# A change to a kernel

A Trainium2 kernel in raw Bass. Each change is traced through the code before it is run; then its result is given, and at the end why.

## The inputs

The reference program's inputs, by name, type and shape:

~~~text
x: float32 [128, 64, 128]
ctx_1024: float32 [128, 64, 128]
mask_BxSxS2_bf0: bool [128, 64, 64]
L0_attn_Wq: float32 [128, 128]
L0_attn_bq: float32 [128]
L0_attn_Wk: float32 [128, 128]
L0_attn_bk: float32 [128]
L0_attn_Wv: float32 [128, 128]
L0_attn_bv: float32 [128]
L0_attn_Wo: float32 [128, 128]
L0_attn_bo: float32 [128]
L0_xattn_Wq: float32 [128, 128]
L0_xattn_Wk: float32 [128, 128]
L0_xattn_Wv: float32 [128, 128]
L0_xattn_Wo: float32 [128, 128]
L0_ffn_W1: float32 [8, 512, 128]
L0_ffn_W2: float32 [8, 128, 512]
L0_ffn_Wr: float32 [8, 128]
~~~

## The kernel

This version passes the check below. Parts that the changes do not touch are left out, as marked.

~~~python
import numpy as np
import concourse.bass as bass
from concourse import mybir
from contextlib import ExitStack
F32, F16, BF16, U8, U32, I32 = (mybir.dt.float32, mybir.dt.float16, mybir.dt.bfloat16, mybir.dt.uint8, mybir.dt.uint32, mybir.dt.int32)
ACT = mybir.ActivationFunctionType
ALU = mybir.AluOpType
AX = mybir.AxisListType
B, S, D = 128, 64, 128
TOK = B * S
P = 128
NT = TOK // P
GT = 4
GTOK = GT * P
G = NT // GT
GB = GTOK // S
HB = GB // 2
E, DFF, FC = 8, 512, 4
# ... lines 19 to 21 left out
IWS = 1.0 / WS
BIG = float(2.0 ** 100)
PAIRS = [(a, b) for a in range(E) for b in range(a + 1, E)]
# ... lines 25 to 31 stand in the diff
RW = ROW // 2
SEG = 16
NX = 24 + P + 3 * NP + 2 + NJ
class Layer:
    def __init__(self, name, heads, cross, w):
        self.name, self.cross = name, cross
        self.dk = D // heads
        self.quads = heads // 4
        self.nh = self.quads * 2
# ... lines 41 to 47 left out
SELF = Layer("self", 8, False, (0, 1, 2, 3))
CROSS = Layer("cross", 16, True, (4, 5, 6, 7))
def wait(eng, sem, value):
    if isinstance(value, int) and value <= 0:
        return
    eng.wait_ge(sem, value)
def wait_apart(eng, sem, value, reached, count):
    value = value if isinstance(value, int) else eng.to_reg(value)
    eng.wait_ge(reached, count)
    wait(eng, sem, value)
# ... lines 58 to 61 left out
def program(nc, x, ctx_in, mask, wstack, biases, w12, wr, const, out):
    ctx = ExitStack()
    with ctx:
        def sb(name, shape, dt):
            return ctx.enter_context(nc.sbuf_tensor(name, shape, dt))
        def sem(name):
            return ctx.enter_context(nc.semaphore(name))
        X = sb("X", [P, NT, D], F32)
        ident = sb("ident", [P, P], F32)
        cst = sb("cst", [P, NX], F32)
        Wf = sb("Wf", [P, 8, D], F32)
# ... lines 73 to 77 left out
        bfull = sb("bfull", [P, 4 * D], F32)
# ... lines 79 to 83 left out
        ones2 = sb("ones2", [P, GTOK], F16)
# ... lines 85 to 103 left out
        for la in (SELF, CROSS):
            vz[la.name] = [sb(f"vz_{la.name}{i}", [P, 2, GT * la.quads, 2, 2, la.dk + 1], F32) for i in range(2)]
        pr2 = sb("pr2", [P, 1024], F32)
# ... lines 107 to 113 stand in the diff
        xs2 = sb("xs2", [P, 2 * GT, D], F32)
        xs = [xs2[:, i * GT:(i + 1) * GT, :] for i in range(2)]
        z = sb("z", [P, GT, D], F32)
        st = sb("st", [P, GT, 6], F32)
# ... lines 118 to 125 left out
        token = rows_out[:, :, D + 2:RW]
        tri = sb("tri", [P, P], F16)
        ident16 = sb("ident16", [P, P], F16)
# ... lines 129 to 141 stand in the diff
        pos = sb("pos", [P, NT], U32)
        place = sb("place", [P, NJ + 1], BF16)
        lot = sb("lot", [P, 2], BF16)
# ... lines 145 to 162 left out
        sh = [qkh, xth2]
        sl = [qkl, xtl2]
        xt = [q[:].rearrange("p (c r) -> p c r", c=2) for q in cth + ctl]
# ... lines 166 to 179 stand in the diff
            sem(n) for n in "pool_ready prep wh_done w_scaled w_high w_low w_split".split())
        var_eps = sem("var_eps")
        ld_c = [sem("ld_c0"), sem("ld_c1")]
        ld_m = [sem("ld_m0"), sem("ld_m1")]
# ... lines 184 to 191 stand in the diff
        ld_t = [sem(f"ld_t{n}") for n in range(4)]
        ld_r = [sem(f"ld_r{n}") for n in range(2)]
        ld_i = [sem(f"ld_i{n}") for n in range(2)]
        put = [[sem(f"put{i}{n}") for n in range(4)] for i in range(2)]
# ... lines 196 to 211 left out
                body(g, g % 2, min(2, G - 1 - g), g // 2)
        def tiles_of(h):
            return bass.ds(h * GT, GT)
# ... lines 215 to 221 stand in the diff
            return vz[la.name][i][S * jp:S * jp + S, b2_, :, jp, :, 0:la.dk]
        @block.sync
        def _(sp):
            sp.dma_start(ident[:], const[:, 0:P]).then_inc(ld_w, 16)
            sp.dma_start(cst[:], const[:, P:P + NX]).then_inc(ld_w, 16)
            sp.dma_start(Wf[:], wstack.rearrange("w p d -> p w d")).then_inc(ld_w, 16)
            sp.dma_start(Wrf[:], wr).then_inc(ld_w, 16)
            sp.dma_start(bfull[0:1, :], biases).then_inc(ld_w, 16)
            sp.dma_start(bfull[1:2, :], biases).then_inc(ld_w, 16)
            for g in range(2):
                sp.dma_start(X[:, g * GT:(g + 1) * GT, :], x_v[g]).then_inc(ld_x[g], 16)
            with sp.Fori(1, G // 2) as j:
                for i in range(2):
                    wait_apart(sp, ld_x[i], 16 * j, ld_x[i], 16)
                    sp.dma_start(X[:, bass.ds((2 * j + i) * GT, GT), :], x_v[bass.ds(2 * j + i, 1)].rearrange("o p t d -> p (o t) d")).then_inc(ld_x[i], 16)
# ... lines 237 to 239 left out
            sp.dma_start(xd.rearrange("(p r) c -> p r c", p=P), blank[:].unsqueeze(1).to_broadcast([P, NTILE, RW])).then_inc(cleared, 16)
            for g in range(2):
                sp.dma_start(cin[g][:], c_v[g]).then_inc(ld_c[g], 16)
                for c in range(2):
                    sp.dma_start(mraw[g][S * c:S * c + S], m_v[g]).then_inc(ld_m[g], 16)
# ... lines 245 to 248 left out
            sc = sems["cross"]
            with sp.Fori(1, G // 2) as j:
                for i in range(2):
# ... lines 252 to 254 left out
                    for c in range(2):
                        sp.dma_start(mraw[i][S * c:S * c + S], m_v[bass.ds(2 * j + i, 1)].rearrange("o q b k -> q (o b) k")).then_inc(ld_m[i], 16)
# ... lines 257 to 291 left out
        def _(pool):
# ... lines 293 to 300 left out
            for la in (SELF, CROSS):
                for v in vz[la.name]:
                    for jp in range(2):
                        for par in range(2):
                            nc.gpsimd.memset(v[S * jp:S * jp + S, par, :, jp, :, la.dk:la.dk + 1], WS).then_inc(pool_ready, 1)
            def stage(g, i, done, transposed):
                if not isinstance(g, int) or g >= 2:
                    wait_apart(pool, transposed, g - 1, pool_ready, POOL_READY)
                nc.gpsimd.tensor_copy(xs[i][:], X[:, bass.ds(g * GT, GT), :]).then_inc(done, 1)
            def inv_std(g, stats_done, before, done):
                wait_apart(pool, stats_done, g + 1, pool_ready, POOL_READY)
                nc.gpsimd.tensor_scalar(ve[:], mv[:, :, 1], EPS, None, ALU.add).then_inc(var_eps, 1)
                pool.wait_ge(var_eps, before + g + 1)
                nc.gpsimd.tensor_tensor(rstd[:], ve[:], mhalf[:], ALU.pow).then_inc(done, 1)
            def convert(g, i):
                wait_apart(pool, ld_m[i], 16 * (g - i) + 32, pool_ready, POOL_READY)
                if not isinstance(g, int) or g >= 2:
                    wait_apart(pool, sems["cross"]["s"], (g - 1) * CROSS.nh, pool_ready, POOL_READY)
                nc.gpsimd.tensor_copy(mbf[i][:], mraw[i][:]).then_inc(mask_done, 1)
            def split(g, i):
                high, low = (whl.rearrange("p (c h d) -> p c h d", h=2, d=P)[:, :, n, :] for n in range(2))
                src = piece[i].rearrange("p (c d) -> p c d", d=P)
                wait_apart(pool, ld_piece[i], 8 * (g - i) + 16, pool_ready, POOL_READY)
                nc.gpsimd.tensor_scalar(src, src, WS, None, ALU.mult).then_inc(w_scaled, 1)
                wait_apart(pool, w_scaled, g + 1, pool_ready, POOL_READY)
                nc.gpsimd.tensor_copy(high, src).then_inc(w_high, 1)
                wait_apart(pool, w_high, g + 1, pool_ready, POOL_READY)
                nc.gpsimd.tensor_tensor(low, src, high, ALU.subtract).then_inc(w_low, 1)
                wait_apart(pool, w_low, g + 1, pool_ready, POOL_READY)
                nc.gpsimd.tensor_copy(W12[:, bass.ds(g * 2 * PIECE, 2 * PIECE)], whl).then_inc(w_split, 1)
            def low_rows(h):
                wait_apart(pool, r_hr, h + 1, pool_ready, POOL_READY)
                nc.gpsimd.tensor_tensor(xhl[:, tiles_of(h), D:2 * D], X[:, tiles_of(h), :], xhl[:, tiles_of(h), 0:D], ALU.subtract).then_inc(r_lr, 1)
            def running(p):
                wait_apart(pool, r_m, p + 1, pool_ready, POOL_READY)
                for t in range(PT):
                    tile = M16[:, tiles_of_pair(p), :][:, t, :]
                    if t:
                        wait_apart(pool, r_s, PT * p + t, pool_ready, POOL_READY)
                        nc.gpsimd.tensor_tensor(S16[:, t, :], S16[:, t - 1, :], tile, ALU.add).then_inc(r_s, 1)
                    elif first_group(p):
                        nc.gpsimd.tensor_copy(S16[:, 0, :], tile).then_inc(r_s, 1)
                    else:
                        wait_apart(pool, r_rank, p, pool_ready, POOL_READY)
                        nc.gpsimd.tensor_tensor(S16[:, 0, :], S16[:, PT - 1, :], tile, ALU.add).then_inc(r_s, 1)
            def send(tiles):
                for t in tiles:
                    if t % SEG == 0 and t >= 2 * SEG:
                        pool.wait_ge(sent[t // SEG - 2], 16 * SEG)
                    nc.gpsimd.indirect_dma_start(out=xd, out_offset=bass.IndirectOffsetOnAxis(ap=pos[:, t:t + 1], axis=0),
                                                 in_=rows_out[:, t, :], in_offset=None).then_inc(sent[t // SEG], 16)
            def attention(la, before, next_opening):
                s = sems[la.name]
                def ahead(g, i):
# ... lines 355 to 371 stand in the diff
                        ahead(g + 2, i)
                    if late:
                        send(SENT_BEFORE[g])
                    if not la.cross and follow == 0:
# ... lines 376 to 383 stand in the diff
                    if late:
                        send(SENT_AFTER[g])
                    if route and i == 1:
                        running(p - 1)
                    if not la.cross:
# ... lines 389 to 394 stand in the diff
            next_opening, next_groups = attention(CROSS, G, None)
            opening, groups = attention(SELF, 0, next_opening)
            opening()
            groups()
# ... lines 399 to 409 stand in the diff
            def give(j, i, more):
                inv_std(j, f_mv, 2 * G, f_rs)
                wait_apart(pool, f_rs, j + 1, pool_ready, POOL_READY)
                nc.gpsimd.tensor_tensor(nmr[:], mneg[:], rstd[:], ALU.mult).then_inc(f_nm, 1)
# ... lines 414 to 434 left out
        def _(pe):
# ... lines 436 to 440 left out
            def attention(la):
                s = sems[la.name]
                us = units(la)
                W = 4 * (la.dk + 1)
                def XT(g, i):
                    pe.wait_ge(s["xs"], g + 1)
                    wait(pe, s["vh"], g)
                    if la.cross:
                        wait(pe, r_xl, g - 3)
# ... lines 450 to 452 left out
                def CT(g, i):
                    pe.wait_ge(ld_c[i], 8 * (g - i) + 16)
                    wait(pe, s["klo"], g)
                    wait(pe, s["zz"], g - 2)
# ... lines 457 to 467 left out
                def Kp(g, i):
# ... lines 469 to 471 left out
                    else:
                        wait(pe, s["zz"], g - 2)
                        proj(M1[:], la.wk, (xth[i][:], xtl[i][:]), 1, s["k"])
                def Vp(g, i):
                    pe.wait_ge(s["ql"], g + 1)
                    src = (cth[i], ctl[i]) if la.cross else (xth[i], xtl[i])
# ... lines 478 to 483 left out
                def scores(g, u, i):
                    n = g * la.nh + u
                    quad, half = us[u]
                    qc, kc = la.classes(quad)
                    wait(pe, s["ex"], n - 1)
# ... lines 489 to 504 left out
                def less_max(g, u):
                    pe.wait_ge(s["mx"], g * la.nh + u + 1)
                    nc.tensor.matmul(SC[u % 2][:].rearrange("p (r k) -> p r k", k=S), negI[:],
                                     mx[u % 2][:].unsqueeze(2).to_broadcast([P, 8, S]),
                                     start=False, stop=True, skip_group_check=True).then_inc(s["inj"], 1)
                def flip(g, u, i):
                    n = g * la.nh + u
                    pe.wait_ge(s["ex"], n + 1)
                    wait(pe, s["ph"], n - 1)
                    for b in range(HB):
                        m = nc.tensor.transpose(TB[u % 2][:, b * P:(b + 1) * P], pr[u % 2][:, b * P:(b + 1) * P], ident[:])
                    m.then_inc(s["t"], 1)
                def values(g, u, i, early=None):
# ... lines 518 to 524 stand in the diff
                        pe.wait_ge(s["vh"], g + 1)
                    for b in range(HB):
# ... lines 527 to 536 stand in the diff
                    m.then_inc(s["at"], 1)
                def O(g, i):
                    pe.wait_ge(s["al"], g + 1)
                    for t in range(GT):
                        c = slice(t * P, (t + 1) * P)
                        m = three(M1[:, c], (ath[:, c], atl[:, c]), (Wh[:, la.wo, :], Wl[:, la.wo, :]), stop=la.cross)
                        if not la.cross:
                            m = nc.tensor.matmul(M1[:, c], ones2[:, 0:P], b2[:, 3 * D:4 * D], start=False, stop=True)
                    m.then_inc(s["o"], 1)
                def RT(h, vh):
                    pe.wait_ge(s["fin"], h + 1)
                    pe.wait_ge(s["vh"], vh)
                    wait(pe, r_xl, h)
# ... lines 550 to 552 left out
                    else:
                        pe.wait_ge(r_lr, h + 1)
                        for t in range(GT):
                            for n in range(2):
                                half = xhl[:, bass.ds(h * GT + t, 1), n * D:(n + 1) * D].rearrange("p o d -> p (o d)")
                                m = nc.tensor.matmul(M0[:, t * P:(t + 1) * P], half, ident16[:], start=n == 0, stop=n == 1)
                    m.then_inc(r_xt, 1)
                def logits(h, dst):
                    pe.wait_ge(r_xl, h + 1)
                    for t in range(GT):
# ... lines 563 to 575 stand in the diff
                    route = la.cross and not (isinstance(g, int) and g < 2)
                    ranked = la.cross and i == 0 and not (isinstance(g, int) and g < 4)
# ... lines 578 to 586 stand in the diff
                            values(g - 1, la.nh - 1, 1 - i)
                        if u + 1 < la.nh:
                            less_max(g, u + 1)
                        elif follow:
# ... lines 591 to 631 left out
                def last_values():
                    values(G - 1, la.nh - 1, 1)
                def last_out():
# ... lines 635 to 648 stand in the diff
            opening(None, None)
            groups()
            opening, groups, closing = attention(CROSS)
            opening(*last)
            groups()
            closing()
            pe.wait_ge(r_lot, 1)
            nc.tensor.matmul(bank[0][0:1, 0:NJ], lot[:, 0:1], place[:, 0:NJ], start=True, stop=True).then_inc(r_word, 1)
# ... lines 657 to 697 left out
            def turn(j, half, word, last):
                base = offsets(word, 0)
                for k in range(4):
                    i, q, follow = 4 * j + k, 4 * half + k, not (last and k == 3)
                    if k == 3 and follow:
                        word = carried()
                    if follow:
                        ahead = offsets(word, (k + 1) % 4)
# ... lines 706 to 717 left out
            first = offsets(word, 0)
# ... lines 719 to 727 left out
        def _(act):
            act.wait_ge(ld_w, 96)
            nc.scalar.activation(Wh[:], Wf[:], ACT.Copy, scale=WS).then_inc(wh_done, 1)
            def attention(la):
# ... lines 732 to 744 left out
                def classes(g, i, part):
                    act.wait_ge(s["qh"], g + 1)
                    act.wait_ge(s["kh"], g + 1)
                    for c in part:
                        src, dst, c = (qh, qzh[i], c) if c < 4 else (kh, kz[la.name][0][i], c - 4)
# ... lines 750 to 760 left out
                def ex(g, u):
                    act.wait_ge(s["inj"], g * la.nh + u + 1)
                    nc.scalar.activation(pr[u % 2][:], SC[u % 2][:], ACT.Exp).then_inc(s["ex"], 1)
                def ph(g, u):
                    act.wait_ge(s["t"], g * la.nh + u + 1)
                    nc.scalar.activation(pt[u % 2][:], TB[u % 2][:], ACT.Copy).then_inc(s["ph"], 1)
                def ah(g):
                    act.wait_ge(s["at"], g + 1)
                    nc.scalar.activation(ath[:], M1[:], ACT.Copy).then_inc(s["ah"], 1)
                def high_rows(h):
                    act.wait_ge(s["fin"], h + 1)
                    nc.scalar.activation(xhl[:, tiles_of(h), 0:D], X[:, tiles_of(h), :], ACT.Copy).then_inc(r_hr, 1)
                def rh(h):
                    act.wait_ge(r_xt, h + 1)
# ... lines 775 to 786 stand in the diff
                            ex(g, u + 1)
                        elif follow:
                            ex(g + 1, 0)
                        if follow:
# ... lines 791 to 826 left out
                def last_out():
                    ah(G - 1)
# ... lines 829 to 837 left out
            opening, groups, last_out = attention(SELF)
# ... lines 839 to 873 left out
        def _(dve):
            links = [0]
            def link(ins):
                links[0] += 1
                ins.then_inc(prep, 1)
                dve.wait_ge(prep, links[0])
# ... lines 880 to 895 left out
            def attention(la):
                s = sems[la.name]
                us = units(la)
                W = 4 * (la.dk + 1)
                def low(dst, psum, high, scale, done):
                    nc.vector.scalar_tensor_tensor(out=dst, in0=psum, scalar=scale, in1=high, op0=ALU.mult, op1=ALU.subtract).then_inc(done, 1)
                def xl(g, i):
                    dve.wait_ge(s["xh"], g + 1)
                    nc.vector.tensor_tensor(xtl[i][:], M0[:], xth[i][:], ALU.subtract).then_inc(s["xl"], 1)
                def cl(g, i):
                    dve.wait_ge(s["ch"], g + 1)
                    nc.vector.tensor_tensor(ctl[i][:], M1[:], cth[i][:], ALU.subtract).then_inc(s["cl"], 1)
# ... lines 908 to 912 left out
                def classes(g, i, part):
                    dve.wait_ge(s["ql"], g + 1)
                    dve.wait_ge(s["klo"], g + 1)
                    for c in part:
                        src, dst, c = (ql, qzl[i], c) if c < 4 else (kl, kz[la.name][1][i], c - 4)
# ... lines 918 to 922 left out
                def top(g, u):
                    n = g * la.nh + u
# ... lines 925 to 943 stand in the diff
                    dve.wait_ge(s["ah"], g + 1)
                    nc.vector.tensor_tensor(atl[:], M1[:], ath[:], ALU.subtract).then_inc(s["al"], 1)
                def xg(g):
                    return X[:, bass.ds(g * GT, GT), :]
                def stats(g):
                    dve.wait_ge(s["o"], g + 1)
                    nc.vector.scalar_tensor_tensor(out=z[:], in0=M1[:].rearrange("p (t d) -> p t d", t=GT), scalar=IWS, in1=xg(g),
                                                   op0=ALU.mult, op1=ALU.add).then_inc(s["zz"], 1)
# ... lines 952 to 955 left out
                def rl(h):
                    dve.wait_ge(r_xh, h + 1)
                    nc.vector.tensor_tensor(rtl, M0[:], rth, ALU.subtract).then_inc(r_xl, 1)
                def body(g, i, follow, p):
# ... lines 960 to 981 stand in the diff
                            top(g + 1, u + 2 - la.nh)
                        if follow:
                            if u == slot(la, "QK"):
                                qkl(g + 1, 1 - i)
                        if u == slot(la, "AT") and not first:
# ... lines 987 to 999 stand in the diff
                        if follow >= 2:
                            if u == slot(la, "XT"):
                                xl(g + 2, i)
                            if la.cross and u == slot(la, "CT"):
# ... lines 1004 to 1010 stand in the diff
                def opening(last):
                    of_q, *of_k = la.class_slots.values()
# ... lines 1013 to 1029 left out
                    top(0, 1)
                    if la.cross:
                        last["finish"]()
# ... lines 1033 to 1044 stand in the diff
                    keep(G - 1, 1, NPAIR - 1, last_lg[1])
                    select(NPAIR - 1)
# ... lines 1047 to 1053 stand in the diff
                    place_rows(1, 1)
                    words()
                return opening, lambda: over_groups(la, dve, body), closing if la.cross else last
# ... lines 1057 to 1064 left out
            def layer_norm(rs_sem, g, dst, done):
                dve.wait_ge(rs_sem, g + 1)
                for t in range(GT):
                    m = nc.vector.tensor_scalar(dst[:, t, :], z[:, t, :], mv[:, t, 0:1], rstd[:, t:t + 1], ALU.subtract, ALU.mult)
                m.then_inc(done, 1)
            low_index = cst[:, 16:24].unsqueeze(1).to_broadcast([P, PT, E])
# ... lines 1071 to 1079 stand in the diff
                steps_done = [0]
                def then(ins, last=False):
                    steps_done[0] += 1
                    if last:
                        ins.then_inc(r_m, 1)
                    else:
                        ins.then_inc(r_pick, 1)
                        dve.wait_ge(r_pick, PICKS * p + steps_done[0])
                dve.wait_ge(r_keep, 2 * p + 2)
# ... lines 1089 to 1106 left out
            def running_on(p):
                dve.wait_ge(r_m, p + 1)
                dve.wait_ge(r_rank, p)
                for t in range(PT):
                    if t:
                        dve.wait_ge(r_s, PT * p + t)
                    nc.vector.tensor_tensor(S16[:, t, :], S16[:, (t - 1) % PT, :], M16[:, PT * p + t, :], ALU.add).then_inc(r_s, 1)
            def keep(h, i, p, src):
                dve.wait_ge(r_lg, h + 1)
                wait(dve, r_m, p)
                nc.vector.tensor_copy(LG[:, i * GT:(i + 1) * GT, :], by_expert(src)).then_inc(r_keep, 1)
            def of_class(p, src):
# ... lines 1119 to 1125 stand in the diff
                nc.vector.tensor_reduce(ranks[:, tiles_of_pair(p)], product, AX.X, ALU.add).then_inc(r_r, 1)
            def gates_of(c):
                dve.wait_ge(r_ex, c + 1)
                ts = chunk(c)
# ... lines 1130 to 1136 left out
                link(nc.vector.tensor_tensor(gates[:, ts, 0], g0, d, ALU.add))
                link(nc.vector.tensor_tensor(gates[:, ts, 1], g1, d, ALU.subtract))
            def capacity(c):
# ... lines 1140 to 1153 stand in the diff
                ts = slice(chunk(c).start + part * n, chunk(c).start + (part + 1) * n)
                def wide(v):
                    return v.unsqueeze(1).to_broadcast([P, n, NP])
# ... lines 1157 to 1159 left out
                else:
                    link(nc.vector.tensor_tensor(f, ranks[:, ts].unsqueeze(2).to_broadcast([P, n, NP]), wide(room), ALU.is_ge))
                    link(nc.vector.tensor_tensor(f, f, wide(more), ALU.mult))
                    link(nc.vector.tensor_tensor(f, f, wide(start), ALU.add))
                    link(nc.vector.tensor_tensor(f, f, M16[:, ts, :], ALU.mult))
# ... lines 1165 to 1173 stand in the diff
            nc.vector.memset(ones_c, 1.0).then_inc(r_r, 1)
            opening, groups, last = attention(SELF)
            opening(None)
# ... lines 1177 to 1181 left out
            def low(i, q):
                dve.wait_ge(f_s, i + 1)
                nc.vector.tensor_tensor(sl[q % 2][:], s32[q % 2], sh[q % 2][:], ALU.subtract).then_inc(f_sl, 1)
            def mix(i, q, e):
# ... lines 1186 to 1189 left out
                z4, add = zr[q // 4][:, q % 4, :], (zr if e else xa)[q // 4][:, q % 4, :]
                nc.vector.scalar_tensor_tensor(out=z4, in0=bank[4 + q % 4][:, e * P:(e + 1) * P], scalar=row_gate[q // 4][:, q % 4, e:e + 1],
                                               in1=add, op0=ALU.mult, op1=ALU.add).then_inc(f_z if e else f_a, 1)
# ... lines 1193 to 1195 left out
            def moments(j):
# ... lines 1197 to 1203 left out
                nc.vector.tensor_scalar(mneg[:], mv[:, :, 0], -1.0, None, ALU.mult).then_inc(f_mv, 1)
# ... lines 1205 to 1229 left out
            mix(NTILE - 1, 3, 1)
            spread(NTILE - 1, 3)
            moments(NJ - 1)
# ... lines 1233 to 1242 stand in the diff
           L0_attn_bo, L0_xattn_Wq, L0_xattn_Wk, L0_xattn_Wv, L0_xattn_Wo, L0_ffn_W1, L0_ffn_W2, L0_ffn_Wr):
    import concourse.bacc as bacc
    from concourse.bass_utils import run_bass_kernel_spmd
# ... lines 1246 to 1252 left out
    const = np.zeros((P, P + NX), np.float32)
    const[:, 0:P] = np.eye(P)
    for la in (SELF, CROSS):
        head = np.arange(P) // la.dk
        quad, pair, second = head // 4, head % 4 // 2, head % 2
# ... lines 1258 to 1260 left out
    const[:, P + 16:P + 24] = np.arange(E) - E
    const[:, P + 24:2 * P + 24] = np.triu(np.ones((P, P)), 1) - 1
    o = 2 * P + 24
# ... lines 1264 to 1271 stand in the diff
    arrays = {
        "x": np.asarray(x), "ctx_in": np.asarray(ctx_1024), "mask": np.asarray(mask_BxSxS2_bf0),
        "wstack": wstack, "biases": biases,
# ... lines 1275 to 1280 left out
    for name, a in arrays.items():
        feeds[f"{name}_dram"] = np.ascontiguousarray(a)
        args.append(nc.dram_tensor(f"{name}_dram", a.shape, mybir.dt.from_np(a.dtype), kind="ExternalInput").ap())
    args.append(nc.dram_tensor("out_dram", (B, S, D), F32, kind="ExternalOutput").ap())
    program(nc, *args)
    return run_bass_kernel_spmd(nc, [feeds], core_ids=[0]).results[0]["out_dram"]
~~~

## The check

Each version is built for the chip and then run in the instruction-level simulator with its race detector on. The run must end, and the outputs must be finite and agree with the reference within bounds. A version can fail by a data race, a semaphore race, a deadlock, NaN or inf, wrong values, a read of memory that it has not written, or a refusal by the build. The simulator fills memory that was never written with NaN and refuses most reads of bytes that still belong to an earlier tile.

## Change 1, to the kernel above

~~~diff
--- before.py
+++ after.py
@@ -25,7 +25,7 @@
 NP = len(PAIRS)
 NTILE = 4 * ((TOK // P + NP - 1 + 3) // 4)
 NJ = NTILE // 4
-GA = 10
+CHUNKS = (0, 10, 16)
 PT = 2 * GT
 NPAIR = G // 2
 ROW = 2 * D + 8
@@ -107,7 +107,7 @@
         pr = [pr2[:, i * 512:(i + 1) * 512] for i in range(2)]
         pt = [sb(f"pt{i}", [P, 512], F32) for i in range(2)]
         mx = [sb(f"mx{i}", [P, 8], BF16) for i in range(2)]
-        rc = [sb(f"rc{i}", [P, HB, 4], F32) for i in range(2)]
+        rc = [sb(f"rc{i}", [P, GB, 4], F32) for i in range(2)]
         at = [sb(f"at{i}", [P, GT, D], F32) for i in range(2)]
         ath = sb("ath", [P, GTOK], F16)
         atl = sb("atl", [P, GTOK], F16)
@@ -129,13 +129,13 @@
         vz_flat = [v[:].rearrange("p a n b c e -> p (a n b c e)") for v in vz["self"]]
         M16 = vz_flat[0].bitcast(F16)[:, 0:NP * NT].rearrange("p (t c) -> p t c", c=NP)
         rth, rtl = (vz_flat[1].bitcast(F16)[:, n * GTOK:(n + 1) * GTOK] for n in range(2))
-        found = vz_flat[1][:, GTOK:GTOK + 2 * GA * NP].rearrange("p (t c) -> p t c", c=NP)
+        found = vz_flat[1][:, GTOK:GTOK + 20 * NP].rearrange("p (t c) -> p t c", c=NP)
         S16 = blow[:].bitcast(F16)[:, 0:PT * NP].rearrange("p (t c) -> p t c", c=NP)
         product = blow[:, PT * NP // 2:PT * NP // 2 + PT * NP].rearrange("p (t c) -> p t c", c=NP)
         left, same = (bfull[:, n * PT * E:(n + 1) * PT * E].rearrange("p (t e) -> p t e", e=E) for n in range(2))
-        best, first, next_best, second, lesser, both, key = (bfull[:, 380 + PT * n:380 + PT * (n + 1)] for n in range(7))
-        LG = bfull[:, 440:440 + PT * E].rearrange("p (t e) -> p t e", e=E)
-        tab = bfull[:, 2 * PT * E:2 * PT * E + 9 * NP].rearrange("p (n c) -> p n c", c=NP)
+        best, first, next_best, second, lesser, both, key = (bfull[:, 440 + PT * n:440 + PT * (n + 1)] for n in range(7))
+        LG = Wf[:].rearrange("p w d -> p (w d)")[:, 10 * NT:10 * NT + PT * E].rearrange("p (t e) -> p t e", e=E)
+        tab = bfull[:, 2 * PT * E:2 * PT * E + 11 * NP].rearrange("p (n c) -> p n c", c=NP)
         gap, turned, ranks, odds, share, gate0, gate1, shift, base = (
             Wf[:].rearrange("p w d -> p (w d)")[:, n * NT:(n + 1) * NT] for n in range(9))
         blocks = Wf[:].rearrange("p w d -> p (w d)")[:, 9 * NT:9 * NT + NP].bitcast(I32)
@@ -166,14 +166,14 @@
         psum = ctx.enter_context(nc.psum_tensor("psum", [P, 8 * 512], F32))
         bank = [psum[:, i * 512:(i + 1) * 512] for i in range(8)]
         SC, TB, PVB, M0, M1 = bank[0:2], bank[2:4], bank[4:6], bank[6], bank[7]
-        lead = PVB[1][:, 144:]
+        lead = [PVB[1][:, 288:], PVB[0][:, 288:]]
         last_lg, last_rk = SC, TB
         def by_expert(v):
             return v[:, 0:GT * E].rearrange("p (t e) -> p t e", e=E)
         def by_class(v):
             return v[:, 0:PT * NP].rearrange("p (t c) -> p t c", c=NP)
         def totals(v):
-            return v[:, PT * NP:PT * NP + NP]
+            return v[:, 0:NP]
         ld_x = [sem("ld_x0"), sem("ld_x1")]
         ld_w, ld_piece = sem("ld_w"), [sem("ld_piece0"), sem("ld_piece1")]
         pool_ready, prep, wh_done, w_scaled, w_high, w_low, w_split = (
@@ -184,8 +184,8 @@
         mask_done = sem("mask_done")
         NAMES = ("xs xt xh xl ct ch cl q qh ql k kh klo kl kz v vh s mx inj ex t ph pv rc nm at ah al o zz st mv rs fin").split()
         sems = {la.name: {n: sem(f"{la.name}_{n}") for n in NAMES} for la in (SELF, CROSS)}
-        r_xt, r_xh, r_xl, r_lg, r_hr, r_lr, r_pick, r_m, r_s, r_rank, r_r, r_prod, r_keep, r_ex, r_pos, r_lot, r_word, r_tab, r_id, cleared = (sem(n) for n in (
-            "r_xt r_xh r_xl r_lg r_hr r_lr r_pick r_m r_s r_rank r_r r_prod r_keep r_ex r_pos r_lot r_word r_tab r_id cleared".split()))
+        r_xt, r_xh, r_xl, r_lg, r_hr, r_lr, r_pick, r_m, r_s, r_rank, r_r, r_prod, r_keep, r_ex, r_pos, r_lot, r_word, r_tab, r_id, r_count, cleared = (sem(n) for n in (
+            "r_xt r_xh r_xl r_lg r_hr r_lr r_pick r_m r_s r_rank r_r r_prod r_keep r_ex r_pos r_lot r_word r_tab r_id r_count cleared".split()))
         sent = [sem(f"sent{n}") for n in range(NT // SEG)]
         f_h, f_si, f_s, f_sl, f_y, f_xs, f_a, f_z, f_st, f_ag, f_mv, f_rs, f_nm, f_fin = (sem(n) for n in (
             "f_h f_si f_s f_sl f_y f_xs f_a f_z f_st f_ag f_mv f_rs f_nm f_fin".split()))
@@ -215,7 +215,8 @@
         def tiles_of_pair(p):
             return bass.ds(p * PT, PT)
         def chunk(c):
-            return slice(0, GA * GT) if c == 0 else slice(GA * GT, NT)
+            return slice(CHUNKS[c] * GT, CHUNKS[c + 1] * GT)
+        first_tables = CHUNKS[1] + 2
         def vsrc(la, b2_, jp):
             return M0[S * b2_:S * b2_ + S, :].rearrange("p (n j c d) -> p n j c d", j=2, c=2, d=la.dk)[:, :, jp]
         def vdst(la, i, b2_, jp):
@@ -355,17 +356,17 @@
                     if not la.cross:
                         wait_apart(pool, ld_x[i], 8 * (g - i) + 16, pool_ready, POOL_READY)
                     stage(g, i, s["xs"], s["xt"])
-                    if la.cross:
-                        convert(g, i)
                 def opening():
                     if la.cross:
                         pool.wait_ge(sems["self"]["xt"], G)
                         pool.wait_ge(sems["self"]["fin"], 2)
-                    ahead(0, 0)
-                    ahead(1, 1)
+                    for g in range(2):
+                        ahead(g, g)
+                        if la.cross:
+                            convert(g, g)
                 def body(g, i, follow, p):
                     route = la.cross and not (isinstance(g, int) and g < 2)
-                    late = la.cross and isinstance(g, int) and g >= GA + 2
+                    late = la.cross and isinstance(g, int) and g >= first_tables
                     if route:
                         low_rows(g - 2)
                     if follow >= 2:
@@ -376,8 +377,10 @@
                         next_opening()
                     if not first_group(g):
                         inv_std(g - 1, s["mv"], before, s["rs"])
-                    if late and g == GA + 2:
-                        pool.wait_ge(r_lr, GA)
+                    if la.cross and follow >= 2:
+                        convert(g + 2, i)
+                    if late and g == first_tables:
+                        pool.wait_ge(r_lr, CHUNKS[1])
                         pool.wait_ge(r_id, 1)
                         pool.wait_ge(cleared, 16)
                         pool.wait_ge(r_pos, 2)
@@ -389,6 +392,8 @@
                         split(g, i)
                 def groups():
                     over_groups(la, pool, body)
+                    if la.cross:
+                        low_rows(G - 2)
                     inv_std(G - 1, s["mv"], before, s["rs"])
                 return opening, groups
             pool.wait_ge(pool_ready, POOL_READY)
@@ -399,11 +404,10 @@
             pool.wait_ge(sems["self"]["fin"], G)
             nc.gpsimd.iota(token, pattern=[[P, NT], [0, 2]], base=0, channel_multiplier=1).then_inc(r_id, 1)
             next_groups()
-            for h in range(G - 2, G):
-                low_rows(h)
+            low_rows(G - 1)
             pool.wait_ge(r_lr, G)
             pool.wait_ge(r_pos, 4)
-            send(range(GA * GT, NT))
+            send(range(chunk(1).start, chunk(1).stop))
             def take(j, i):
                 wait_apart(pool, ld_r[i], 8 * (j - i) + 16, pool_ready, POOL_READY)
                 nc.gpsimd.tensor_tensor(xa[i], row16[i][:, :, 0:D], row16[i][:, :, D:2 * D], ALU.add).then_inc(f_xs, 1)
@@ -518,7 +522,13 @@
                     n = g * la.nh + u
                     quad, half = us[u]
                     pe.wait_ge(s["ph"], n + 1)
-                    wait(pe, s["nm"], n - 1)
+                    if not la.cross:
+                        wait(pe, s["nm"], n - 1)
+                        dst = PVB[u % 2]
+                    else:
+                        if u % 2 == 0:
+                            wait(pe, s["nm"], g * (la.nh // 2) + u // 2 - 1)
+                        dst = PVB[u // 2 % 2][:, u % 2 * HB * W:]
                     if early:
                         early()
                     if u == 0:
@@ -527,10 +537,10 @@
                         bb = half * HB + b
                         c = slice(b * P, (b + 1) * P)
                         v = vz[la.name][i][:, bb % 2, (bb // 2) * la.quads + quad].rearrange("p j c d -> p (j c d)")
-                        m = nc.tensor.matmul(PVB[u % 2][:, b * W:(b + 1) * W], pt[u % 2][:, c], v, start=True, stop=True)
+                        m = nc.tensor.matmul(dst[:, b * W:(b + 1) * W], pt[u % 2][:, c], v, start=True, stop=True)
                     m.then_inc(s["pv"], 1)
                 def AT(g, i):
-                    pe.wait_ge(s["nm"], (g + 1) * la.nh)
+                    pe.wait_ge(s["nm"], (g + 1) * (la.nh // 2 if la.cross else la.nh))
                     pe.wait_ge(s["klo"], min(g + 3, G) if isinstance(g, int) else g + 3)
                     for t in range(GT):
                         m = nc.tensor.transpose(M1[:, t * P:(t + 1) * P], at[i][:, t, :], ident[:])
@@ -563,13 +573,13 @@
                         rows = [q[:, t * P:(t + 1) * P] for q in (rth, rtl)]
                         m = three(by_expert(dst)[:, t, :], rows, (Wrh[:], Wrl[:]), skip_group_check=True)
                     m.then_inc(r_lg, 1)
-                def rank(p, dst, total=False):
+                def count(dst):
+                    nc.tensor.matmul(totals(dst), ones2[:, 0:P], S16[:, PT - 1, :], start=True, stop=True, skip_group_check=True).then_inc(r_count, 1)
+                def rank(p, dst):
                     pe.wait_ge(r_s, PT * (p + 1))
                     flat = dst[:, 0:PT * NP]
                     nc.tensor.matmul(flat, tri[:], M16[:, tiles_of_pair(p), :].rearrange("p t c -> p (t c)"), start=True, stop=False, skip_group_check=True)
                     m = nc.tensor.matmul(flat, ones2[:, 0:P], S16.rearrange("p t c -> p (t c)"), start=False, stop=True, skip_group_check=True)
-                    if total:
-                        m = nc.tensor.matmul(totals(dst), ones2[:, 0:P], S16[:, PT - 1, :], start=True, stop=True, skip_group_check=True)
                     m.then_inc(r_rank, 1)
                 def body(g, i, follow, p):
                     first = first_group(g)
@@ -578,9 +588,13 @@
                     for u in range(la.nh):
                         flip(g, u, i)
                         if ranked and u == slot(la, "RANK"):
-                            values(g, u - 1, i, lambda: rank(p - 2, lead, isinstance(g, int) and g == GA + 2))
+                            values(g, u - 1, i, lambda: rank(p - 2, lead[0]))
                         elif route and u == slot(la, "LG"):
-                            values(g, u - 1, i, lambda: logits(g - 2, lead))
+                            def narrow():
+                                if isinstance(g, int) and g == first_tables:
+                                    count(lead[1][:, GT * E:])
+                                logits(g - 2, lead[1])
+                            values(g, u - 1, i, narrow)
                         elif u > 0:
                             values(g, u - 1, i)
                         elif not first:
@@ -635,14 +649,16 @@
                     AT(G - 1, 1)
                     O(G - 1, 1)
                 def closing():
+                    last_values()
                     RT(G - 2, G)
-                    last_values()
+                    AT(G - 1, 1)
                     rank(NPAIR - 2, last_rk[0])
                     logits(G - 2, last_lg[0])
-                    last_out()
+                    O(G - 1, 1)
                     RT(G - 1, G)
                     logits(G - 1, last_lg[1])
-                    rank(NPAIR - 1, last_rk[1], True)
+                    rank(NPAIR - 1, last_rk[1])
+                    count(last_rk[1][:, PT * NP:])
                 return opening, lambda: over_groups(la, pe, body), closing if la.cross else (last_values, last_out)
             pe.wait_ge(prep, PREP)
             opening, groups, last = attention(SELF)
@@ -775,12 +791,12 @@
                     wait(act, r_lg, h)
                     nc.scalar.activation(rth, M0[:], ACT.Copy).then_inc(r_xh, 1)
                 def odds_of(c):
-                    act.wait_ge(r_m, GA // 2 if c == 0 else NPAIR)
+                    act.wait_ge(r_m, CHUNKS[c + 1] // 2)
                     nc.scalar.activation(odds[:, chunk(c)], gap[:, chunk(c)], ACT.Exp, scale=IWS).then_inc(r_ex, 1)
                 def body(g, i, follow, p):
                     route = la.cross and not (isinstance(g, int) and g < 2)
                     for u in range(la.nh):
-                        if la.cross and u == 0 and isinstance(g, int) and g == GA + 2:
+                        if la.cross and u == 0 and isinstance(g, int) and g == first_tables:
                             odds_of(0)
                         ph(g, u)
                         if u + 1 < la.nh:
@@ -925,19 +941,22 @@
                     dve.wait_ge(s["s"], n + 1)
                     nc.vector.tensor_reduce(mx[u % 2][:], SC[u % 2][:].rearrange("p (r k) -> p r k", k=S), AX.X, ALU.max).then_inc(s["mx"], 1)
                 def norm(g, u, i):
-                    n = g * la.nh + u
                     quad, half = us[u]
-                    dve.wait_ge(s["pv"], n + 1)
-                    pv = PVB[u % 2][:, 0:HB * W].rearrange("p (b jc e) -> p b jc e", b=HB, jc=4)
-                    nc.vector.reciprocal(rc[u % 2][:], pv[:, :, :, la.dk]).then_inc(s["rc"], 1)
+                    many = 2 * HB if la.cross else HB
+                    dve.wait_ge(s["pv"], g * la.nh + u + 1)
+                    n = g * (la.nh // 2) + u // 2 if la.cross else g * la.nh + u
+                    k = (u // 2 if la.cross else u) % 2
+                    raw = PVB[k][:, 0:many * W]
+                    recip = rc[k][:, 0:many]
+                    nc.vector.reciprocal(recip, raw.rearrange("p (b jc e) -> p b jc e", b=many, jc=4)[:, :, :, la.dk]).then_inc(s["rc"], 1)
                     dve.wait_ge(s["rc"], n + 1)
+                    ts = slice(0, GT) if la.cross else slice(half * 2, half * 2 + 2)
                     for c in range(2):
                         for b2_ in range(2):
                             rows = slice(S * c, S * c + S)
-                            src = PVB[u % 2][rows, 0:HB * W].rearrange("p (t b j c e) -> p t b j c e", t=HB // 2, b=2, j=2, c=2)[:, :, b2_, :, c, 0:la.dk]
-                            r = rc[u % 2][rows].rearrange("p (t b) (j c) -> p t b j c", b=2, c=2)[:, :, b2_, :, c].unsqueeze(3).to_broadcast([S, HB // 2, 2, la.dk])
-                            dst = at[i][S * b2_:S * b2_ + S, half * 2:half * 2 + 2, :].rearrange(
-                                "p t (c n j e) -> p t c n j e", c=2, n=la.quads, j=2)[:, :, c, quad]
+                            src = raw[rows].rearrange("p (t b j c e) -> p t b j c e", t=many // 2, b=2, j=2, c=2)[:, :, b2_, :, c, 0:la.dk]
+                            r = recip[rows].rearrange("p (t b) (j c) -> p t b j c", b=2, c=2)[:, :, b2_, :, c].unsqueeze(3).to_broadcast([S, many // 2, 2, la.dk])
+                            dst = at[i][S * b2_:S * b2_ + S, ts, :].rearrange("p t (c n j e) -> p t c n j e", c=2, n=la.quads, j=2)[:, :, c, quad]
                             m = nc.vector.tensor_tensor(dst, src, r, ALU.mult)
                     m.then_inc(s["nm"], 1)
                 def al(g):
@@ -960,22 +979,23 @@
                     first = first_group(g)
                     route = la.cross and not (isinstance(g, int) and g < 2)
                     ranked = la.cross and i == 0 and not (isinstance(g, int) and g < 4)
-                    tables = la.cross and isinstance(g, int) and g == GA + 2
+                    tables = la.cross and isinstance(g, int) and g == first_tables
                     for u in range(la.nh):
                         if u == slot(la, "O") + 1 and not first:
                             stats(g - 1)
-                        if ranked and u == slot(la, "RANK"):
+                        if ranked and u == slot(la, "RANK") + 1:
                             dve.wait_ge(s["pv"], g * la.nh + u)
-                            of_class(p - 2, lead)
+                            of_class(p - 2, lead[0])
+                        if route and u == slot(la, "LG") + 1:
+                            dve.wait_ge(s["pv"], g * la.nh + u)
                             if tables:
-                                whole(lead)
-                        if route and u == slot(la, "LG"):
-                            dve.wait_ge(s["pv"], g * la.nh + u)
-                            keep(g - 2, i, p - 1, lead)
-                        if u > 0:
-                            norm(g, u - 1, i)
-                        elif not first:
-                            norm(g - 1, la.nh - 1, 1 - i)
+                                whole(0, lead[1][:, GT * E:])
+                            keep(g - 2, i, p - 1, lead[1])
+                        if not la.cross or u % 2 == 0:
+                            if u > 0:
+                                norm(g, u - 1, i)
+                            elif not first:
+                                norm(g - 1, la.nh - 1, 1 - i)
                         if u + 2 < la.nh:
                             top(g, u + 2)
                         elif follow:
@@ -987,13 +1007,12 @@
                             al(g - 1)
                         if tables and u == 1:
                             gates_of(0)
-                        if ranked and u == slot(la, "OWN"):
+                        if ranked and u == slot(la, "RANK") + 1:
                             own_rank(p - 2)
-                            if tables:
-                                capacity(0)
-                        if tables and u == slot(la, "OWN") + 1:
+                        if tables and u == slot(la, "LG") + 1:
+                            capacity(0)
                             place_rows(0, 0)
-                        if tables and u == slot(la, "OWN") + 2:
+                        if tables and u == slot(la, "LG") + 2:
                             place_rows(0, 1)
                         if route and u == slot(la, "RT"):
                             rl(g - 2)
@@ -1004,7 +1023,7 @@
                                 cl(g + 2, i)
                         if follow and u in la.class_slots:
                             classes(g + 1, 1 - i, la.class_slots[u])
-                        if u == slot(la, "O") + 1 and not first:
+                        if u == slot(la, "FIN") and not first:
                             finish(g - 1)
                     if route and i == 1:
                         select(p - 1)
@@ -1033,12 +1052,12 @@
                 last = {"norm": lambda: norm(G - 1, la.nh - 1, 1), "al": lambda: al(G - 1),
                         "stats": lambda: stats(G - 1), "finish": lambda: finish(G - 1)}
                 def closing():
+                    last["norm"]()
                     rl(G - 2)
-                    last["norm"]()
                     last["al"]()
-                    last["stats"]()
                     of_class(NPAIR - 2, last_rk[0])
                     own_rank(NPAIR - 2)
+                    last["stats"]()
                     keep(G - 2, 0, NPAIR - 1, last_lg[0])
                     last["finish"]()
                     rl(G - 1)
@@ -1047,7 +1066,7 @@
                     running_on(NPAIR - 1)
                     gates_of(1)
                     of_class(NPAIR - 1, last_rk[1])
-                    whole(last_rk[1])
+                    whole(1, last_rk[1][:, PT * NP:])
                     own_rank(NPAIR - 1)
                     capacity(1)
                     place_rows(1, 0)
@@ -1071,9 +1090,10 @@
             o = 24 + P
             code, steps = cst[:, o:o + NP], cst[:, o + NP:o + 3 * NP]
             lane_rows = cst[:, o + 3 * NP:o + 3 * NP + 1]
-            room, start, ends, more, shifted, ones_c, past, past_b = (tab[:, n] for n in (0, 1, 2, 4, 5, 6, 7, 8))
-            ends_both = tab[:, 2:4].rearrange("p n c -> p (n c)")
-            past_both = tab[:, 7:9].rearrange("p n c -> p (n c)")
+            room, start, more, shifted, ones_c = (tab[:, n] for n in (0, 1, 5, 6, 7))
+            ends = [tab[:, 2 + c] for c in range(2)]
+            past = tab[:, 8]
+            ends_all, past_all = (tab[:, n:n + 2].rearrange("p n c -> p (n c)") for n in (2, 8))
             def each(v):
                 return v.unsqueeze(2).to_broadcast([P, PT, E])
             def select(p):
@@ -1119,7 +1139,8 @@
                 dve.wait_ge(r_rank, p + 1)
                 dve.wait_ge(r_r, p + 1)
                 nc.vector.tensor_tensor(product, M16[:, tiles_of_pair(p), :], by_class(src), ALU.mult).then_inc(r_prod, 1)
-            def whole(src):
+            def whole(c, src):
+                dve.wait_ge(r_count, c + 1)
                 link(nc.vector.tensor_scalar(blocks, totals(src), float(P - 1), None, ALU.add))
             def own_rank(p):
                 dve.wait_ge(r_prod, p + 1)
@@ -1140,14 +1161,14 @@
                 link(nc.vector.tensor_scalar(blocks, blocks, 7, None, ALU.arith_shift_right))
                 if c == 0:
                     link(nc.vector.tensor_scalar(room, blocks, float(P), None, ALU.mult))
-                    link(nc.vector.tensor_tensor_scan(tab[:, 2], ones_c, room, 0.0, ALU.mult, ALU.add))
-                    link(nc.vector.tensor_tensor(start, tab[:, 2], room, ALU.subtract))
+                    link(nc.vector.tensor_tensor_scan(ends[0], ones_c, room, 0.0, ALU.mult, ALU.add))
+                    link(nc.vector.tensor_tensor(start, ends[0], room, ALU.subtract))
                 else:
                     link(nc.vector.tensor_scalar(shifted, blocks, float(P), None, ALU.mult))
                     link(nc.vector.tensor_tensor(more, shifted, room, ALU.subtract))
                     link(nc.vector.tensor_tensor_scan(past, ones_c, more, 0.0, ALU.mult, ALU.add))
-                    link(nc.vector.tensor_scalar(tab[:, 3], past, tab[:, 2, NP - 1:NP], None, ALU.add))
-                    link(nc.vector.tensor_tensor(more, tab[:, 3], shifted, ALU.subtract))
+                    link(nc.vector.tensor_scalar(ends[c], past, ends[c - 1][:, NP - 1:NP], None, ALU.add))
+                    link(nc.vector.tensor_tensor(more, ends[c], shifted, ALU.subtract))
                     link(nc.vector.tensor_tensor(more, more, start, ALU.subtract))
             def place_rows(c, part):
                 n = (chunk(c).stop - chunk(c).start) // 2
@@ -1165,9 +1186,9 @@
                 link(nc.vector.tensor_reduce(base[:, ts], f, AX.X, ALU.add))
                 nc.vector.tensor_tensor(pos[:, ts], base[:, ts], ranks[:, ts], ALU.add).then_inc(r_pos, 1)
             def words():
-                link(nc.vector.tensor_scalar(past_both, ends_both, lane_rows, None, ALU.is_le))
-                link(nc.vector.tensor_tensor(past_both, past_both, steps, ALU.mult))
-                link(nc.vector.tensor_reduce(best[:, 0:1], past_both, AX.X, ALU.add))
+                link(nc.vector.tensor_scalar(past_all, ends_all, lane_rows, None, ALU.is_le))
+                link(nc.vector.tensor_tensor(past_all, past_all, steps, ALU.mult))
+                link(nc.vector.tensor_reduce(best[:, 0:1], past_all, AX.X, ALU.add))
                 nc.vector.tensor_scalar(lot[:, 0:1], best[:, 0:1], 1.0, None, ALU.add).then_inc(r_lot, 1)
                 dve.wait_ge(r_word, 1)
                 nc.vector.tensor_copy(tabw[0:1, :], bank[0][0:1, 0:NJ]).then_inc(r_tab, 1)
@@ -1233,10 +1254,10 @@
 POOL_READY = 5 + 4 * 4 + 4
 PREP = 12
 PICKS = 15
-SENT_BEFORE = {12: range(0), 13: range(4, 12), 14: range(15, 24), 15: range(28, 37)}
-SENT_AFTER = {12: range(0, 4), 13: range(12, 15), 14: range(24, 28), 15: range(37, 40)}
-SLOTS = {"self": {"QK": 0, "V": 1, "AT": 1, "O": 2, "XT": 3},
-         "cross": {"QK": 0, "V": 2, "AT": 3, "O": 4, "XT": 5, "CT": 6, "HIGH": 1, "RANK": 2, "OWN": 3, "RT": 4, "LG": 6}}
+SENT_BEFORE = {12: range(0), 13: range(4, 10), 14: range(15, 22), 15: range(28, 35)}
+SENT_AFTER = {12: range(0, 4), 13: range(10, 15), 14: range(22, 28), 15: range(35, 40)}
+SLOTS = {"self": {"QK": 0, "V": 1, "AT": 1, "O": 2, "XT": 3, "FIN": 3},
+         "cross": {"QK": 0, "V": 2, "AT": 3, "O": 4, "XT": 5, "CT": 6, "FIN": 7, "HIGH": 1, "RT": 3, "RANK": 3, "LG": 5}}
 def slot(la, what):
     return SLOTS[la.name][what]
 def kernel(x, ctx_1024, mask_BxSxS2_bf0, L0_attn_Wq, L0_attn_bq, L0_attn_Wk, L0_attn_bk, L0_attn_Wv, L0_attn_bv, L0_attn_Wo,
@@ -1264,8 +1285,8 @@
     first, second = (np.array([pair[n] for pair in PAIRS]) for n in range(2))
     rows = E * first + second
     const[:, o:o + NP] = rows - 9 * E
-    const[:, o + NP:o + 2 * NP] = np.append(np.diff(rows), rows[0] - rows[-1])
-    const[:, o + 2 * NP:o + 3 * NP] = np.append(np.diff(rows), 0)
+    steps = [np.append(np.diff(rows), last) for last in [rows[0] - rows[-1]] * 1 + [0]]
+    const[:, o + NP:o + 3 * NP] = np.concatenate(steps)
     const[:, o + 3 * NP] = np.arange(P) * P
     lanes = np.arange(NTILE)
     const[lanes, P + NX - NJ + lanes // 4] = float(E) ** (2 * (lanes % 4))
~~~

### Trace

1. Hunks, in order.
- `GA` becomes `CHUNKS = (0, 10, 16)`, feeding `chunk`, `first_tables` = 12 and `odds_of`.
- `rc` grows to `[P, GB, 4]`, 64 bytes more per buffer.
- `found` keeps 20*NP columns. The scratch vectors move to `bfull` 440, `LG` to `Wf` 640, and `tab` grows to 11 rows.
- `lead` becomes a list: `PVB[1]` and `PVB[0]`, each from column 288. `totals` now starts at column 0.
- `r_count` is new.
- Pool: `convert` moves after `inv_std`; `low_rows(G - 2)` moves before the last `inv_std`.
- PE: cross `values` puts two units in one bank. `AT` counts half as many `nm`. `count` is split from `rank`. `closing` is reordered.
- DVE: one cross `norm` per two units. Routing reads, `capacity`, `place_rows` and `finish` change slots. `closing` is reordered.
- The send ranges, `SLOTS` and the host's `steps` change.

2. Sizes. GB = 8, HB = 4, NP = 28, PT = 8, NT = 64. Cross has dk = 8, quads = 4, nh = 8, W = 36, so one unit takes 144 columns and two take 288. The rank needs 224 columns and 288+224 = 512, exactly one bank. Logits take 32 columns and the count 28, at 288..348 of `PVB[0]`. Self has W = 68, so 272 columns in its own bank. In `closing`, `last_rk[1][:, 224:252]` is inside the bank. No matmul crosses a bank.

3. Aliased SBUF. In `bfull`, `left` and `same` end at 128, `tab` runs 128..436, and the seven vectors run 440..496 of 512. In `Wf`, the nine arrays end at 576, `blocks` at 604, and `LG` takes 640..704 of 1024. `found` ends at 512+560 = 1072, and a self `vz` row is 2*8*2*2*17 = 1088 floats. Could `Wf` still hold weights when `LG` is written? `gap` and the others already reuse it in the routing phase, and `keep` starts at cross group 2. Other aliases in lines 145 to 162 are left out.

4. Does the new `norm` view match what `values` writes? Even u fills columns 0..143 and odd u 144..287 of `PVB[u // 2 % 2]`. `raw` splits as t=4, b=2, j=2, c=2, e=9, product 288. Block b of the second unit is index 4+b, which matches `bb = half * HB + b` if odd units have half 1 and share the quad. The body of `units` is left out. `src`, `r` and `dst` are all [64, 4, 2, 8]. Each multiply has one PSUM input and one SBUF input, which VectorE may take. `recip` is [P, 8, 4], matching the enlarged `rc`.

5. Bank reuse between PE and VectorE. Per the Trainium skill's PSUM page, two engines on one bank and quadrant at once collide even at disjoint columns, so whole banks must be ordered.
- Unit 0 of group g writes `PVB[0]` after `nm` >= 4g-1, which means pair 2 of g-1 is finished.
- Unit 2 writes `PVB[1]` after `nm` >= 4g, pair 3 of g-1.
- Unit 4 waits 4g+1 and unit 6 waits 4g+2.
- Odd units need no wait, because VectorE touches the bank only after `pv` counts the odd unit: `norm` runs at even u with u-1.
For g=0 the values are -1, 0, 1, 2, and the first two are skipped. For g=15, unit 6 waits 62. `nm` ends at 64, and `AT(15)` waits (15+1)*4 = 64.

6. Routing in `lead`. `rank` runs as `early()` of `values(g, 2)`, after the wait for 4g, and writes `PVB[1]`. VectorE reads it at u=4 after `pv` >= 8g+4, so units 2 and 3 are written. `norm(g, 3)` follows the read on the strict VectorE FIFO, and unit 6 waits for that `nm`. `narrow` runs in `values(g, 4)` after 4g+1 and writes `PVB[0]`. VectorE reads at u=6 after `pv` >= 8g+6, then `norm(g, 5)`, and unit 0 of g+1 waits 4(g+1)-1 = 4g+3, that pair. Both banks are covered.

7. Do the later matmuls with `start=True` damage logits or rank? That flag clears bits, not data. Each group in the bank completes before the next begins, and the columns are disjoint. The results stand.

8. `count`. At g=12, u=3, `rank(4)` waits `r_s` >= 40, so `S16[:, 7]` holds the totals of groups 0..9, which is chunk 0. `count` runs at u=5 on the same PE. Could Pool's `running(5)` overwrite `S16` first? It runs in Pool's body 13 and waits `r_m` >= 6. That comes from `select(5)` at the end of VectorE's group 13, after `whole(0, ...)` waited `r_count` >= 1 in group 12. The overwrite is ordered. In `closing`, the second `count` follows `rank(7)`, which waits `r_s` >= 64, and `whole(1, ...)` waits 2. Only PE increments `r_count`.

9. Can VectorE's even-slot waits block? At u=4 it needs `values(g, 3)`, which PE issues after `flip(4)`. That needs `less_max(4)` from PE's u=3 and `top(4)` from VectorE's u=2. At u=6, `top(6)` was at u=4. At u=0, `top(g, 0)` was at u=6 of g-1. Unit 4 on PE needs `norm(g, 1)` from VectorE's u=2. No cycle.

10. Slot moves. `RT(g-2)` at u=3 needs `fin` >= g-1, from `finish(g-2)` at u=7 of g-1. That needs Pool's `inv_std(g-2)`, whose moments come from `stats` at u=5. `rl` at u=3 precedes logits at u=5, which wait `r_xl`. `XT(g+2)` at u=5 waits `r_xl` >= g-1, so M0 is free of the routing tile. `stats(g)` rewrites `z` only in group g+1, behind its wait for `O(g)`, which waited for `al(g)`, issued on VectorE after `finish(g-1)`.

11. `convert(g+2)` now follows `inv_std(g-1)`. It waits `s` >= 8(g+1), all scores of g. The mask for g+2 is first needed by scores issued late in g+1. `opening` keeps the order stage, convert, stage, convert.

12. Tables. `gates_of(0)` is at u=1 and `own_rank(4)` at u=4; `whole`, `capacity(0)` and `place_rows(0, 0)` are at u=6, the second half at u=7. Pool waits `r_pos` >= 2 only after `inv_std(11)`, so `finish(11)` is not blocked. Sends cover 0..3, 4..14, 15..27, 28..39 without gap, then 40..63. The send at t=32 waits `sent[0]` = 256, all issued. `past_all` and `steps` both have 56 columns, and the host's values for `steps` are unchanged.

13. `closing`. PE now runs `last_values`, `RT(14)`, `AT(15)`, `rank(6)`, `logits(14)`, `O(15)`; VectorE runs `norm`, `rl(14)`, `al`, `of_class(6)`, `own_rank`, `stats`, `keep`. `AT` needs the `norm`, logits need `rl`, `O` needs `al`, and `stats` needs `O`; each producer is earlier. TB and SC are free: `last_values` has waited for the last `ph`.

14. Does Pool's `low_rows(14)` before `inv_std(15)` deadlock? It waits `r_hr` >= 15, from ScalarE's `high_rows(14)`, which needs `finish(14)` at u=7 of group 15. Pool has already served that with `inv_std(14)`. The place of `high_rows(14)` in ScalarE's ending is left out; only if it stood behind work needing `fin` = 16 would there be a cycle. The printed lines show none.

15. No fault follows from the printed lines. The riskiest new access is routing data sharing banks with the paired value products. It is closed by `wait(pe, s["nm"], g * (la.nh // 2) + u // 2 - 1)` together with the `pv` wait before each lead read. The residual risk is the unseen ScalarE ending and the unit order. The forecast is a pass.

Verdict before the run: it passes the check (chance of passing: 72 in 100).

### Result

The version failed with a data race.

~~~text
PsumBankConflict: PSUM bank conflict (core 0): DVE READ(psum) and the earlier PE WRITE(psum) both use PSUM bank 3, partitions 0-31, and nothing orders them: the earlier instruction is PE instruction #5906 and engine DVE is only synchronized with PE instructions through #5905.
Prior Instruction I-5608 :  PE Matmult out=[dt.float32@psum_set+1760:[[4096, 128], [1, 28]]] in=[dt.float16@blow_set+196:[[1024, 128], [1, 28]], dt.float16@ones2_set:[[512, 128], [1, 128]]] start_tensor_calc=True stop_tensor_calc=True tile_size=(128, 128) tile_position=(0, 0)  update:S[r_count]++1
Current Instruction I-11418 : DVE TensorTensor wait:S[r_r]>=8 out=[dt.float32@blow_set+112:[[512, 128], [1, 224]]] in=[dt.float16@vz_self0_set+1568:[[2176, 128], [1, 224]], dt.float32@psum_set+1536:[[4096, 128], [1, 224]]] op=AluOpType.mult  update:S[r_prod]++1
~~~

## Trying a fix

The earlier access is PE #5906, the `r_count` matmul of `closing`. It writes 28 columns at psum offset 1760 = 1536 + 224, in bank 3, which is `last_rk[1]`. The current access is the `product` multiply of `of_class(NPAIR - 1, last_rk[1])` (`r_r` >= 8, source at 1536). Its `r_rank` >= 8 covers PE only through #5905. The change moved the `r_rank` increment ahead of the count, while `whole`, which waits `r_count` >= 2, stands after `of_class`. Disjoint columns do not help within one bank. A repair can put the read behind `r_count`. Running `whole` first does so with the existing wait; `count` cannot simply precede `rank`, which holds the `r_s` wait. At g = 12 both lead banks are read behind later `pv` counts, so that place is sound.

~~~diff
--- before.py
+++ after.py
@@ -1066,6 +1066,6 @@
                     running_on(NPAIR - 1)
                     gates_of(1)
+                    whole(1, last_rk[1][:, PT * NP:])
                     of_class(NPAIR - 1, last_rk[1])
-                    whole(1, last_rk[1][:, PT * NP:])
                     own_rank(NPAIR - 1)
                     capacity(1)
~~~

The first VectorE access to bank 3 in this ending now waits `r_count` >= 2, the last PE write there, and `of_class` follows on the same engine. PE needs nothing from either call before `count`, so no cycle arises. `blocks` is written earlier but next read by `capacity(1)`, and the `prep` links stay in program order. No count or space total changes. The remaining risk is a fault in the last table steps, which the first one hid. Chance of passing: 90 in 100.

The patched version passed the check.

The pass confirms that the reversed order leaves no unordered access for the check; the patched version was not run on a chip. The patch cures the fault and keeps the whole change. It gives up only the chance for the `product` multiply to start before `count` and the `blocks` link are done. A `dve.wait_ge(r_count, 2)` ahead of `of_class` would be another place. `count` could also stand before `rank` if it had an `r_s` wait of its own.

## Why change 1 failed

The deciding rule is from the Trainium skill's PSUM page: a TensorE write and a VectorE read of one bank and quadrant at the same time collide even at disjoint columns. Before the change the total matmul stood inside `rank`, ahead of its increment, so one wait covered both results.

On a chip an overlap raises the error and spoils the read. Not run; `gates_of(1)` lies between `running_on` and the read, so an overlap on a given run is likely rare.

The trace in hindsight. Step 8 stopped short. What it says holds, but it paired the closing `count` only with its own reader: "`whole(1, ...)` waits 2". It did not ask which semaphore guards the other read of that bank, the one in `of_class`. Step 5 had already stated the whole-bank rule, yet it was applied only to `PVB`.

Step 13 repeated the omission. It listed VectorE's sequence only as far as `keep` and called TB free because the last `ph` was past, without asking who reads TB between `rank` and `count`. Step 15 then said that no fault follows from the printed lines, which is false, and it placed the risk in the paired value products.

Setting VectorE's `closing` beside PE's, call by call, with the semaphore that each read of TB waits for, would have shown the gap.

To carry over. When a matmul is split off behind a new semaphore but still writes a PSUM bank shared with an earlier result, check every VectorE or ScalarE access to the same bank and quadrants, disjoint columns included. Each must be ordered against the split-off matmul: either the access waits for the matmul, or the matmul waits for the access.
